# A change to a kernel

A Trainium2 kernel in raw Bass. Each change is traced through the code before it is run; then its result is given, and at the end why.

## The inputs

From the reference program:

~~~python
kernel_name = 'mk_perceiver_d1_seqx_r2_a373e8'
~~~

The reference program's inputs, by name, type and shape:

~~~text
x: float32 [8, 64, 512]
ctx_1024: float32 [8, 1601, 512]
mask_BxS2_if0: int32 [8, 1601]
L0_xattn_Wk: float32 [512, 512]
L0_xattn_bk: float32 [512]
L0_xattn_Wv: float32 [512, 512]
L0_xattn_bv: float32 [512]
L0_xattn_Wq: float32 [512, 512]
L0_xattn_bq: float32 [512]
L0_xattn_Woff: float32 [80, 512]
L0_xattn_boff: float32 [80]
L0_xattn_Wo: float32 [512, 512]
L0_xattn_bo: float32 [512]
L0_attn_log_A: float32 [512]
L0_attn_W_B: float32 [512, 512]
L0_attn_b_B: float32 [512]
L0_attn_W_C: float32 [512, 512]
L0_attn_b_C: float32 [512]
L0_attn_W_D: float32 [512, 512]
L0_attn_b_D: float32 [512]
L0_attn_log_dt: float32 [1]
L0_ffn_router_weight: float32 [16, 512]
L0_ffn_router_bias: float32 [16]
L0_ffn_w_gate: float32 [16, 256, 512]
L0_ffn_w_up: float32 [16, 256, 512]
L0_ffn_w_down: float32 [16, 512, 256]
~~~

## The kernel

This version passes the check below. Parts that the changes do not touch are left out, as marked.

~~~python
from contextlib import ExitStack
import numpy as np
import concourse.bass as bass
from concourse import mybir
P = 128
B, S, D, M = 8, 64, 512, 1601
T = B * S
NT = T // P
KC = D // P
H, NK = 16, 5
HD = D // H
NB = 13
DEAD = 32
E, I = 16, 256
EPS = 1e-5
MAGIC = 12582912.0
ALU = mybir.AluOpType
ACT = mybir.ActivationFunctionType
AX = mybir.AxisListType
F32 = mybir.dt.float32
F16 = mybir.dt.float16
I32 = mybir.dt.int32
C_BOFF, C_REF, C_BQ, C_BB, C_LOGA, C_DT, C_VLD, C_NEGP, C_N = 0, 2, 4, 8, 12, 16, 17, 18, 19
INPUTS = [
    ("x", (T, D), F32), ("ctx", (NB, P, B, KC, P), F32), ("mask", (P, B, 13), I32),
    ("wkv", (P, KC, 2 * D), F32), ("bkv", (1, 2 * D), F32), ("wq", (P, KC, D), F32),
    ("woff", (P, KC, 2, 104), F32), ("cols", (P, C_N), F32), ("loc", (1, T), F32),
    ("sel", (104, 40), F16), ("zsel", (P, 254), F32), ("bsel", (P, 64, P), F16),
    ("ident", (P, P), F32), ("vld", (NB, P, 1), F32), ("wo", (P, 8, D), F32),
    ("rows", (3, D), F32), ("wb", (P, KC, D), F32), ("wc", (P, KC, D), F32),
    ("wd", (P, KC, D), F32), ("rw", (P, KC, E), F32), ("rb", (1, E), F32),
    ("low", (1, 16 + 256), F32), ("wgu", (E, P, KC, 2 * I), F32), ("wdn", (E, P, 2, D), F32),
]
class Queue:
    def __init__(self, sem):
        self.sem, self.n, self.at, self.items, self.last = sem, 0, {}, [], None
    def do(self, fn, mark=None, wait=()):
        if mark:
            self.n += 1
            self.at[mark] = self.n
            self.last = mark
        self.items.append((fn, mark, wait))
def emit(q, eng, queues, dsem):
    seen = {}
    for fn, mark, wait in q.items:
        for w in wait:
            who, what = w.split(".", 1)
            sem, value = (dsem[what], 16) if who == "d" else (queues[who].sem, queues[who].at[what])
            if seen.get((who, what) if who == "d" else who, 0) < value:
                seen[(who, what) if who == "d" else who] = value
                eng.wait_ge(sem, value)
        ins = fn()
        if mark:
            ins.then_inc(q.sem, 1)
def program(nc, io, out):
    with ExitStack() as ctx:
        def sb(name, shape, dt=F32):
            return ctx.enter_context(nc.sbuf_tensor(name, shape, dt))
        def sem(name):
            return ctx.enter_context(nc.semaphore(name))
        acc_r = sb("acc_r", [P, 20480])
# ... lines 62 to 64 left out
        qm_r = sb("qm_r", [P, 4096])
        w_r = sb("w_r", [P, 5120])
        ix = sb("ix", [104, 2 * T])
        rp = sb("rp", [104, 2 * T], F16)
        bkv = sb("bkv", [P, 2 * D])
        sel = sb("sel", [104, 40], F16)
        cols = sb("cols", [P, C_N])
        ident = sb("ident", [P, P])
        mk = sb("mk", [P, B, 13], I32)
        ones = sb("ones", [P, P])
        zsel = sb("zsel", [P, 254])
        st6 = sb("st6", [P, NT, 6])
        st2 = sb("st2", [P, NT, 2])
        rstd = sb("rstd", [P, NT])
        small = sb("small", [P, 64])
        flagi = sb("flagi", [1, 1], I32)
        vcol = sb("vcol", [P, 1])
        tmpg = sb("tmpg", [P, 320])
        rbt = sb("rbt", [P, E])
        lowt = sb("lowt", [P, 272])
        comb = sb("comb", [P, NT, E])
        psum = ctx.enter_context(nc.psum_tensor("psum", [P, 8, 512], F32))
        def bank(i):
            return psum[:, i, :]
        acc = acc_r[:, :].rearrange("p (u c) -> p u c", c=320)
        kv = kv_r[:, :].rearrange("p (b e) -> p b e", b=B)
        wkv = wkv_r[:, :].rearrange("p (k e) -> p k e", k=KC)
        ctxt = ctx_r[:, :].rearrange("p (b k m) -> p b k m", b=B, k=KC)
        qm = qm_r[:, :].rearrange("p (t n) -> p t n", t=8)
        hat = w_r[:, :].rearrange("p (s r n) -> p s r n", s=2, r=10)
        def part(base, off, n):
            return base[:, off:off + n]
        def tile4(base, off):
            return part(base, off, 2048).rearrange("p (k n) -> p k n", k=4)
        xa, xna, xta, wq, qpt = (tile4(acc_r, 2048 * i) for i in range(5))
        woff = part(acc_r, 10240, KC * 208).rearrange("p (k g c) -> p k g c", k=KC, g=2)
        pos = [acc_r[0:104, 11264 + 1024 * i:12288 + 1024 * i] for i in range(4)]
        loct = acc_r[0:104, 15360:15872]
        bsel = kv_r[:, 0:4096].bitcast(F16).rearrange("p (u c) -> p u c", c=P)
        wo = kv_r[:, 4096:8192].rearrange("p (t n) -> p t n", t=8)
        sc = w_r[:, 0:320]
        ex = w_r[:, 320:640]
        mn = w_r[:, 640:704]
        sm = w_r[:, 704:768]
        rc = w_r[:, 768:832]
        at_hi = w_r[:, 1024:1184].bitcast(F16)
        at_lo = w_r[:, 1184:1344].bitcast(F16)
        ctxp = wkv_r[:, :].rearrange("p (t n) -> p t n", t=8)
        xr = tile4(ctx_r, 0)
        rowt = ctx_r[:, 2048:2048 + 3 * D].rearrange("p (r n) -> p r n", r=3)
        wb, wc = tile4(qm_r, 0), tile4(qm_r, 2048)
        wd = tile4(w_r, 2048)
        xn2, xt2, bu, coef, xs, xn3, xt3 = (tile4(acc_r, 2048 * i) for i in range(7))
        abar = small[:, 0:4]
        dtc = small[:, 4:5]
        rw = w_r[:, 0:KC * E].rearrange("p (k e) -> p k e", k=KC)
        silu = acc_r[:, 0:1024]
        hid = acc_r[:, 1024:2048].rearrange("p (i n) -> p i n", i=2)
        NW = 4
        wbufs = [kv_r[:, 0:3072], kv_r[:, 3072:6144], acc_r[:, 14336:17408], acc_r[:, 17408:20480]]
        rt = [acc_r[:, 4096 + 1024 * i:5120 + 1024 * i] for i in range(4)]
        Q = {k: Queue(sem("s_" + k)) for k in "vaps"}
        V, A, PE, SP = Q["v"], Q["a"], Q["p"], Q["s"]
        dsem = {}
        ve, ae, pe, sp = nc.vector, nc.scalar, nc.tensor, nc.sync
        s_out = sem("s_out")
        def load(name, dst, src, wait=()):
            dsem[name] = sem("d_" + name)
            SP.do(lambda: sp.dma_start(dst, src).then_inc(dsem[name], 16), wait=wait)
        auto = [0]
        def v(fn, mark=None, wait=()):
            if mark is None:
                auto[0] += 1
                mark = f"auto{auto[0]}"
            own = ("v." + V.last,) if V.last else ()
            V.do(fn, mark, own + tuple(wait))
        def vi(fn, mark, wait=()):
            V.do(fn, mark, wait)
        load("x", xa, io["x"].rearrange("(m p) d -> p m d", p=P))
        load("cols", cols[:, :], io["cols"])
        load("ident", ident[:, :], io["ident"])
        load("wq", wq, io["wq"])
        load("woff", woff, io["woff"])
        load("mask", mk[:, :, :], io["mask"])
        load("loc", loct, io["loc"].broadcast_to([104, T]))
        load("ctx0", ctxt, io["ctx"][0])
        load("wkv", wkv, io["wkv"])
        load("bkv", bkv[:, :], io["bkv"].broadcast_to([P, 2 * D]))
        load("sel", sel[:, :], io["sel"])
        load("zsel", zsel[:, :], io["zsel"])
        load("rb", rbt[:, :], io["rb"].broadcast_to([P, E]))
        load("low", lowt[:, :], io["low"].broadcast_to([P, 272]))
        def layernorm(tag, src, dst, wait):
            for m in range(NT):
                vi(lambda m=m: ve.bn_stats(st6[:, m, :], src[:, m, :]), f"{tag}.st{m}", wait)
            for m in range(NT):
                vi(lambda m=m: ve.bn_aggr(st2[:, m, :], st6[:, m, :]), f"{tag}.ag{m}", (f"v.{tag}.st{m}",))
            v(lambda: ve.tensor_scalar(rstd[:, :], st2[:, :, 1], EPS, None, ALU.add), f"{tag}.var")
            A.do(lambda: ae.activation(rstd[:, :], rstd[:, :], ACT.Sqrt), f"{tag}.sd", (f"v.{tag}.var",))
            v(lambda: ve.reciprocal(rstd[:, :], rstd[:, :]), f"{tag}.rs", (f"a.{tag}.sd",))
            for m in range(NT):
                vi(lambda m=m: ve.tensor_scalar(dst[:, m, :], src[:, m, :], st2[:, m, 0:1], rstd[:, m:m + 1],
                                                ALU.subtract, ALU.mult), f"{tag}.xn{m}", (f"v.{tag}.rs",))
        def transposed(tag, src, dst, base, wait):
            for k in range(KC):
                for m in range(NT):
                    PE.do(lambda k=k, m=m: pe.transpose(psum[:, base + k, m * P:(m + 1) * P],
                                                        src[:, m, k * P:(k + 1) * P], ident[:, :]),
                          f"{tag}.t{k}" if m == NT - 1 else None,
                          (f"v.{tag}.xn{m}", "d.ident") + tuple(wait))
            for k in range(KC):
                A.do(lambda k=k: ae.activation(dst[:, k, :], bank(base + k), ACT.Copy), f"{tag}.xt{k}",
                     (f"p.{tag}.t{k}",))
        def product(banks, lhs, rhs, n, mark, wait=(), rows=P, cols_=D):
            for k in range(n):
                PE.do(lambda k=k: pe.matmul(banks[0:rows, 0:cols_], lhs(k), rhs(k), start=(k == 0), stop=(k == n - 1)),
                      mark if k == n - 1 else None, wait if k == 0 else ())
        vi(lambda: ve.memset(ones[:, :], 1.0), "ones")
        layernorm("l1", xa, xna, ("d.x",))
# ... lines 184 to 202 left out
        def kv_proj(j):
            b, half = j // 2, j % 2
            product(bank(4 + j % 4), lambda k: ctxt[:, b, k, :], lambda k: wkv[:, k, half * D:(half + 1) * D], KC,
                    f"kv{j}", ("d.ctx0", "d.wkv", f"v.q{j}" if j < 4 else f"v.kv{j - 4}"))
        def kv_evac(j):
            b, half = j // 2, j % 2
            vi(lambda: ve.scalar_tensor_tensor(out=kv[:, b, half * D:(half + 1) * D],
                                               in0=bkv[:, half * D:(half + 1) * D], scalar=cols[:, C_VLD:C_VLD + 1],
                                               in1=bank(4 + j % 4), op0=ALU.mult, op1=ALU.add),
               f"kv{j}", (f"p.kv{j}", "d.bkv", "d.cols"))
# ... lines 213 to 216 left out
        steps = []
        def pstep(fn, mark=None, wait=()):
            steps.append((fn, mark, wait))
        msb = small[0:104, 16:24]
        inv = small[0:104, 24:32]
        def by_batch(ap):
            return ap.unsqueeze(1).unsqueeze(3).broadcast_to([104, 2, B, S])
        def four(ap):
            return ap.rearrange("p (g b q) -> p g b q", g=2, b=B)
        pstep(lambda: ve.tensor_scalar(msb, psum[0:104, 2, 0:B], -1.0, float(M - 1), ALU.mult, ALU.add), "len",
# ... lines 227 to 256 left out
        while steps or evacs:
            for _ in range(3):
                if steps:
                    fn, mark, wait = steps.pop(0)
                    v(fn, mark and "pos." + mark, tuple(wait) + ("d.cols",))
            if evacs and pos_at >= 1 or not steps:
                kv_evac(evacs.pop(0)) if evacs else None
# ... lines 264 to 270 left out
        def head_row(t, r):
            h = 2 * t + r // 5
            return h // 8, (h % 8) * 5 + r % 5
        def spread(t, half, c, slot):
            out_ = []
            for i, r in enumerate(range(*chunks[c])):
                g, row = head_row(t, r)
                out_.append(lambda i=i, g=g, row=row: pe.matmul(
                    psum[:, 2 * slot + i // 2, (i % 2) * 256:(i % 2) * 256 + 256],
                    sel[:, row:row + 1].broadcast_to([104, P]),
                    rp[:, g * T + half * 256:g * T + half * 256 + 256], start=True, stop=True))
            return out_
        def hat_abs(s, c, slot):
            r0, r1 = chunks[c]
            n = (r1 - r0) * 256
            src = psum[:, 2 * slot:2 * slot + 2, :].rearrange("p a n -> p (a n)")[:, 0:n]
            return ae.activation(hat[:, s, r0:r1, :].rearrange("p r n -> p (r n)"), src, ACT.Abs,
                                 bias=cols[:, C_NEGP:C_NEGP + 1])
        def hat_low(s, c):
            w = hat[:, s, chunks[c][0]:chunks[c][1], :]
            return ve.tensor_scalar(w, w, 1.0, 1.0, ALU.min, ALU.subtract)
        def sampled(t, half, bb, s, g):
            b = 4 * half + bb
            out_ = []
            for i in range(2):
                h = 2 * t + i
                out_.append(lambda i=i, h=h: pe.matmul(
                    psum[64 * i:64 * i + 64, g, 0:320], kv[:, b, h * 64:(h + 1) * 64],
                    hat[:, s, 5 * i:5 * i + 5, bb * S:(bb + 1) * S], start=True, stop=True))
            return out_
        def weighed(out_, t, b, g):
            return ve.tensor_tensor(out_.rearrange("p (k q) -> p k q", k=NK),
                                    psum[:, g, 0:320].rearrange("p (k q) -> p k q", k=NK),
                                    qm[:, t, b * S:(b + 1) * S].unsqueeze(1).broadcast_to([P, NK, S]), ALU.mult)
        def pe_spread(n, c):
            t, half = units[n]
            x = 3 * n + c
            fns = spread(t, half, c, x % 2)
            w = ("v.pos.rp", "d.sel", "v.flag") + ((f"a.hat{x - 2}",) if x >= 2 else ("a.l1.xt3",))
            for i, fn in enumerate(fns):
                PE.do(fn, f"sp{x}" if i == len(fns) - 1 else None, w)
        def pe_sample(n):
            t, half = units[n]
            for bb in range(4):
                y = 4 * n + bb
                w = (f"v.low{3 * n + 2}", "v.kv15") + ((f"v.g{y - 4}",) if y >= 4 else ())
                fns = sampled(t, half, bb, n % 2, 4 + y % 4)
                for i, fn in enumerate(fns):
                    PE.do(fn, f"g{y}" if i == 1 else None, w)
        NU = len(units)
# ... lines 321 to 340 left out
        g_ini = sem("g_ini")
        def rest(eng, who, body, first=None, last=None):
            def run():
                val = eng.value_load(flagi[0:1, 0:1], min_val=0, max_val=1)
                with eng.If(val):
                    if first:
                        first()
                    with eng.Fori(1, NB) as j:
                        body(j)
                        if who != "s":
                            eng.sem_inc(g_arr, 1)
                            eng.wait_ge(g_go[who], 1)
                            eng.sem_clear(g_go[who])
                        else:
                            eng.wait_ge(g_arr, 3)
                            for s in g_all:
                                eng.sem_clear(s)
                            for s in g_go.values():
                                eng.sem_inc(s, 1)
            return run
        def rest_sp(j):
            sp.dma_start(ctx_r[:, :], io["ctx"].rearrange("j p b k m -> j p (b k m)")[bass.DynSlice(j, 1), :, :]
                         .rearrange("a p n -> (a p) n")).then_inc(g_d, 16)
            sp.dma_start(vcol[:, :], io["vld"][bass.DynSlice(j, 1), :, :].rearrange("a p n -> (a p) n")).then_inc(g_d, 16)
            sp.wait_ge(g_d, 32)
        def rest_v(j):
            ve.tensor_scalar(t1g, ix[:, :], 66.0, -66.0, ALU.min, ALU.max).then_inc(g_rp, 1)
            ve.wait_ge(g_rp, 1)
            ve.tensor_copy(rp[:, :], t1g).then_inc(g_rp, 1)
            ve.wait_ge(g_rp, 2)
            ve.tensor_tensor(rp[64:104, :], t1g[64:104, :], rp[64:104, :], ALU.subtract).then_inc(g_rp, 1)
            ve.wait_ge(g_rp, 3)
            ve.tensor_scalar(ix[:, :], ix[:, :], -128.0, None, ALU.add).then_inc(g_rp, 1)
# ... lines 374 to 395 left out
        def rest_v_first():
            ve.tensor_scalar(ix[:, :], ix[:, :], float(DEAD + 1 - P - 64), None, ALU.add).then_inc(g_ini, 1)
            ve.wait_ge(g_ini, 1)
        def rest_a(j):
            for n in range(NU):
                for c in range(3):
                    x = 3 * n + c
                    ae.wait_ge(g_sp, x + 1)
                    if n >= 1:
                        ae.wait_ge(g_gp, 4 * n)
                    hat_abs(0, c, x % 2).then_inc(g_hat, 1)
        def rest_p(j):
            pe.wait_ge(g_d, 32)
            for j2 in range(16):
                b, half = j2 // 2, j2 % 2
                if j2 >= 4:
                    pe.wait_ge(g_kvv, j2 - 3)
                for k in range(KC):
                    mm = pe.matmul(bank(4 + j2 % 4), ctxt[:, b, k, :], wkv[:, k, half * D:(half + 1) * D],
                                   start=(k == 0), stop=(k == KC - 1))
                mm.then_inc(g_kvp, 1)
            pe.wait_ge(g_rp, 3)
            pe.wait_ge(g_kvv, 16)
            for n in range(NU):
                t, half = units[n]
                for c in range(3):
                    x = 3 * n + c
                    if x >= 2:
                        pe.wait_ge(g_hat, x - 1)
                    for fn in spread(t, half, c, x % 2):
                        mm = fn()
                    mm.then_inc(g_sp, 1)
                pe.wait_ge(g_low, 3 * n + 3)
                for bb in range(4):
                    y = 4 * n + bb
                    if y >= 4:
                        pe.wait_ge(g_gv, 2 * (y - 3))
                    for fn in sampled(t, half, bb, 0, 4 + y % 4):
                        mm = fn()
                    mm.then_inc(g_gp, 1)
        first_done = ("v.g63", "p.g63", "v.flag")
        SP.do(rest(sp, "s", rest_sp), wait=first_done)
        V.do(rest(ve, "v", rest_v, first=rest_v_first), wait=first_done)
        A.do(rest(ae, "a", rest_a), wait=first_done)
        PE.do(rest(pe, "p", rest_p), wait=first_done)
        vi(lambda: ve.memset(small[0:1, 40:41], 0.0), "rest")
        free = ("v.rest",)
# ... lines 443 to 449 left out
        for u in range(64):
            PE.do(lambda u=u: pe.matmul(psum[:, 0, 0:320], zsel[:, 126 - 2 * u:254 - 2 * u], acc[:, u, :],
                                        start=(u == 0), stop=(u == 63)), "score" if u == 63 else None,
                  ("v.rest", "d.zsel", "a.hat47"))
        def kq(ap):
            return ap.rearrange("p (k q) -> p k q", k=NK)
        def qk(ap):
            return ap.rearrange("p (k q) -> p q k", k=NK)
        def over_k(ap):
            return ap.unsqueeze(1).broadcast_to([P, NK, S])
        v(lambda: ve.tensor_copy(sc, psum[:, 0, 0:320]), None, ("p.score",))
# ... lines 461 to 468 left out
        v(lambda: ve.tensor_tensor(at_lo, ex, at_hi, ALU.subtract), "at")
        for u in range(64):
# ... lines 471 to 476 left out
            if u % 4 == 3:
                v(lambda u=u: ve.tensor_reduce(
                    wkv_r[:, (u - 3) * S:(u + 1) * S].rearrange("p (u q) -> p u q", u=4),
                    acc[:, u - 3:u + 1, :].rearrange("p u (k q) -> p u q k", k=NK), AX.X, ALU.add), f"ctx{u}")
        def add_row(r, dst, wait):
            vi(lambda: ve.tensor_tensor(dst, dst, rowt[:, r, :].unsqueeze(1).broadcast_to([P, NT, D]), ALU.add),
               f"row{r}", wait)
        add_row(0, xr, ("d.x2", "d.rows"))
        for m in range(NT):
# ... lines 486 to 495 left out
        for k in range(KC):
            v(lambda k=k: ve.tensor_copy(coef[:, k, :], abar[:, k:k + 1].broadcast_to([P, T])), None, ("a.abar",))
        v(lambda: ve.memset(coef.rearrange("p k (b t) -> p k b t", b=B)[:, :, :, 0:1], 0.0), "coef")
        for m in range(4):
            product(bank(m), lambda k, m=m: wb[:, k, m * P:(m + 1) * P], lambda k: xt2[:, k, :], KC, f"bu{m}",
                    ("a.l2.xt3", "d.wb", "v.x1.3"))
            v(lambda m=m: ve.tensor_scalar(bu[:, m, :], bank(m), cols[:, C_BB + m:C_BB + m + 1], dtc, ALU.add,
                                           ALU.mult), f"bu{m}", (f"p.bu{m}",))
            v(lambda m=m: ve.tensor_tensor_scan(xs[:, m, :], coef[:, m, :], bu[:, m, :], 0.0, ALU.mult, ALU.add),
              f"xs{m}")
        add_row(1, xr, ("v.l2.xn3",))
        v(lambda: ve.tensor_copy(small[:, 49:50], small[:, 48:49]))
        add_row(2, xr, ("v.row1",))
        for m in range(NT):
            for i in range(2 * KC):
                lhs, w, k = (xt2, wd, i) if i < KC else (xs, wc, i - KC)
                PE.do(lambda m=m, i=i, lhs=lhs, w=w, k=k: pe.matmul(
                    bank(4 + m), lhs[:, k, m * P:(m + 1) * P], w[:, k, :], start=(i == 0), stop=(i == 7)),
                    f"y{m}" if i == 7 else None, ("d.wd", "d.wc") if i < KC else (f"v.xs{k}",))
            v(lambda m=m: ve.tensor_tensor(xr[:, m, :], xr[:, m, :], bank(4 + m), ALU.add), f"x2.{m}", (f"p.y{m}",))
        load("rw", rw, io["rw"], ("v.at", "v.ctx63", "p.av63"))
        for e in range(E):
            w = wbufs[e % NW]
            wait = (f"p.gd{e - NW}",) if e >= NW else (("p.o3", "p.av63") if e < 2 else ("v.ctx63",))
            load(f"wgu{e}", w[:, 0:2048].rearrange("p (k n) -> p k n", k=KC), io["wgu"][e], wait)
            load(f"wdn{e}", w[:, 2048:3072].rearrange("p (i n) -> p i n", i=2), io["wdn"][e], wait)
        layernorm("l3", xr, xn3, ("v.x2.3",))
        transposed("l3", xn3, xt3, 0, ("v.bu3",))
        for m in range(NT):
            for k in range(KC):
                PE.do(lambda m=m, k=k: pe.matmul(psum[:, 4, m * E:(m + 1) * E], xt3[:, k, m * P:(m + 1) * P],
                                                 rw[:, k, :], start=(k == 0), stop=(k == 3)),
                      "route" if m == 3 and k == 3 else None, ("a.l3.xt3", "d.rw", "v.x2.3"))
        s0, s1, s2, s3 = rt
        scr = s0[:, 0:64]
        cho = s0[:, 64:128]
        prs = s0[:, 128:144 + 80]
        grp = s0[:, 256:272]
        gsel = s0[:, 272:288]
        mch = s0[:, 320:384]
        msel = s0[:, 384:448]
        wsum = s0[:, 448:452]
        A.do(lambda: ae.activation(scr, psum[:, 4, 0:64], ACT.Sigmoid), "scr", ("p.route", "v.xs3"))
        v(lambda: ve.tensor_tensor(cho.rearrange("p (m e) -> p m e", m=NT), scr.rearrange("p (m e) -> p m e", m=NT),
                                   rbt[:, :].unsqueeze(1).broadcast_to([P, NT, E]), ALU.add), None,
          ("a.scr", "d.rb", "p.y3"))
        c4 = cho.rearrange("p (g i) -> p g i", i=4)
        pr = s0[:, 128:224].rearrange("p (g j) -> p g j", j=6)
# ... lines 544 to 546 left out
        v(lambda: ve.tensor_reduce(grp, pr, AX.X, ALU.max))
        def ranked(val, n, rows, low, gt, ge, out_, keep):
            vv = val.rearrange("p (r i) -> p r i", i=n)
            other = vv.unsqueeze(2).broadcast_to([P, rows, n, n])
            mine = vv.unsqueeze(3).broadcast_to([P, rows, n, n])
            g4 = gt.rearrange("p (r i j) -> p r i j", r=rows, i=n)
            e4 = ge.rearrange("p (r i j) -> p r i j", r=rows, i=n)
            g3 = gt.rearrange("p (r c) -> p r c", r=rows)
            e3 = ge.rearrange("p (r c) -> p r c", r=rows)
            lw = low.unsqueeze(1).broadcast_to([P, rows, n * n])
            v(lambda: ve.tensor_tensor(g4, other, mine, ALU.is_gt))
            v(lambda: ve.tensor_tensor(e4, other, mine, ALU.is_equal))
            v(lambda: ve.tensor_tensor(e3, e3, lw, ALU.mult))
            v(lambda: ve.tensor_tensor(gt, gt, ge, ALU.add))
            v(lambda: ve.tensor_reduce(out_, g4, AX.X, ALU.add))
            v(lambda: ve.tensor_scalar(out_, out_, float(keep), None, ALU.is_lt))
        vi(lambda: ve.memset(small[:, 50:51], 0.0), "lowok", ("d.low",))
        ranked(grp, 4, NT, lowt[:, 0:16], s1[:, 0:64], s1[:, 64:128], gsel, 2)
        g3 = gsel.unsqueeze(2).broadcast_to([P, 16, 4])
        m3 = mch.rearrange("p (g i) -> p g i", i=4)
        v(lambda: ve.tensor_tensor(m3, c4, g3, ALU.mult))
        v(lambda: ve.tensor_scalar(gsel, gsel, 1.0, 1e9, ALU.subtract, ALU.mult))
        v(lambda: ve.tensor_tensor(m3, m3, g3, ALU.add))
        ranked(mch, E, NT, lowt[:, 16:272], s2, s3, msel, 4)
        v(lambda: ve.tensor_tensor(msel, msel, scr, ALU.mult))
        v(lambda: ve.tensor_reduce(wsum, msel.rearrange("p (m e) -> p m e", m=NT), AX.X, ALU.add))
        v(lambda: ve.tensor_scalar(wsum, wsum, 1e-20, None, ALU.add))
        v(lambda: ve.reciprocal(wsum, wsum))
        v(lambda: ve.tensor_scalar(wsum, wsum, 2.5, None, ALU.mult))
        v(lambda: ve.tensor_tensor(comb[:, :, :], msel.rearrange("p (m e) -> p m e", m=NT),
                                   wsum.unsqueeze(2).broadcast_to([P, NT, E]), ALU.mult), "comb")
        def weights(e):
            w = wbufs[e % NW]
            return w[:, 0:2048].rearrange("p (k n) -> p k n", k=KC), w[:, 2048:3072].rearrange("p (i n) -> p i n", i=2)
        def gate_up(e):
            gu, _ = weights(e)
            for i in range(4):
                product(bank(i), lambda k, i=i: gu[:, k, i * P:(i + 1) * P], lambda k: xt3[:, k, :], KC, f"gu{e}.{i}",
                        (f"d.wgu{e}",) + ((f"v.h{e - 1}",) if e else ("a.l3.xt3",)))
        def hidden(e):
            A.do(lambda: ae.activation(silu, psum[:, 0:2, :].rearrange("p a n -> p (a n)"), ACT.Silu), f"si{e}",
                 (f"p.gu{e}.1",) + ((f"v.h{e - 1}",) if e else ("p.l2.t3", "p.y3", "v.x2.3")))
            vi(lambda: ve.tensor_tensor(hid.rearrange("p i n -> p (i n)"), silu,
                                        psum[:, 2:4, :].rearrange("p a n -> p (a n)"), ALU.mult), f"h{e}",
               (f"a.si{e}", f"p.gu{e}.3") + ((f"p.gd{e - 1}",) if e else ("v.comb",)))
        def down(e):
            _, dn = weights(e)
            for m in range(NT):
                product(bank(4 + m), lambda k, m=m: hid[:, k, m * P:(m + 1) * P], lambda k: dn[:, k, :], 2,
                        f"gd{e}" if m == NT - 1 else f"gd{e}.{m}",
                        (f"d.wdn{e}", f"v.h{e}", f"v.e{e - 1}.{m}" if e else "a.scr"))
        def add_expert(e):
            for m in range(NT):
                vi(lambda m=m: ve.scalar_tensor_tensor(out=xr[:, m, :], in0=bank(4 + m), scalar=comb[:, m, e:e + 1],
                                                       in1=xr[:, m, :], op0=ALU.mult, op1=ALU.add), f"e{e}.{m}",
                   (f"p.gd{e}" if m == NT - 1 else f"p.gd{e}.{m}", f"v.e{e - 1}.{m}" if e else "v.comb"))
        gate_up(0)
        hidden(0)
        for e in range(E):
            down(e)
            if e + 1 < E:
                gate_up(e + 1)
            add_expert(e)
            if e + 1 < E:
                hidden(e + 1)
        for m in range(NT):
            SP.do(lambda m=m: sp.dma_start(out.rearrange("(m p) d -> p m d", p=P)[:, m, :], xr[:, m, :])
                  .then_inc(s_out, 16), wait=(f"v.e{E - 1}.{m}",))
        SP.do(lambda: sp.wait_ge(s_out, 16 * NT))
        block = ctx.enter_context(nc.Block())
        @block.sync
        def _(eng):
            emit(SP, eng, Q, dsem)
        @block.vector
        def _(eng):
            emit(V, eng, Q, dsem)
        @block.scalar
        def _(eng):
            emit(A, eng, Q, dsem)
        @block.tensor
        def _(eng):
            emit(PE, eng, Q, dsem)
def laid_out(a):
    def kt(w):
        return np.ascontiguousarray(w.T.reshape(KC, P, w.shape[0]).transpose(1, 0, 2))
    f = np.float32
    c = a["ctx_1024"]
    ring = np.zeros((B, NB * P, D), c.dtype)
    ring[:, 0:DEAD] = c[:, M - DEAD:]
    ring[:, DEAD + 1:M + 1] = c[:, :M - DEAD]
    ctx = ring.reshape(B, NB, P, KC, P).transpose(1, 4, 0, 3, 2)
    mask = np.zeros((B, P * 13), a["mask_BxS2_if0"].dtype)
    mask[:, :M] = a["mask_BxS2_if0"]
    wk, wv = a["L0_xattn_Wk"], a["L0_xattn_Wv"]
    wkv = np.stack([wk.reshape(H, HD, D), wv.reshape(H, HD, D)], 1).reshape(2 * D, D)
    bkv = np.stack([a["L0_xattn_bk"].reshape(H, HD), a["L0_xattn_bv"].reshape(H, HD)], 1).reshape(1, 2 * D)
    woff = np.zeros((2, 104, D), f)
    boff = np.zeros((2, 104), f)
    ref = np.zeros((2, 104), f)
    for g in range(2):
        for o in (0, 64):
            woff[g, o:o + 40] = a["L0_xattn_Woff"][40 * g:40 * g + 40]
            boff[g, o:o + 40] = a["L0_xattn_boff"][40 * g:40 * g + 40]
            ref[g, o:o + 40] = np.tile(np.arange(NK) - 3, 8)
# ... lines 651 to 669 left out
    for u in range(64):
        bsel[2 * u, u, 32:64] = 1
        bsel[2 * u + 1, u, 96:128] = 1
    wo = np.zeros((P, 8, D), f)
    wot = a["L0_xattn_Wo"].T.reshape(8, 2, HD, D)
    wo[32:64] = wot[:, 0].transpose(1, 0, 2)
    wo[96:128] = wot[:, 1].transpose(1, 0, 2)
    low4 = (np.arange(4)[None, :] < np.arange(4)[:, None]).astype(f)
    low16 = (np.arange(16)[None, :] < np.arange(16)[:, None]).astype(f)
    wg, wu = a["L0_ffn_w_gate"], a["L0_ffn_w_up"]
    wgu = np.concatenate([wg, wu], 1).transpose(0, 2, 1).reshape(E, KC, P, 2 * I).transpose(0, 2, 1, 3)
    wdn = a["L0_ffn_w_down"].transpose(0, 2, 1).reshape(E, 2, P, D).transpose(0, 2, 1, 3)
    return {
        "x": a["x"].reshape(T, D), "ctx": ctx, "mask": mask.reshape(B, P, 13).transpose(1, 0, 2), "wkv": kt(wkv),
        "bkv": bkv, "wq": kt(a["L0_xattn_Wq"]),
        "woff": woff.transpose(2, 0, 1).reshape(KC, P, 2, 104).transpose(1, 0, 2, 3), "cols": cols,
        "loc": np.tile(np.arange(S), B).astype(f)[None], "sel": sel, "zsel": zsel, "bsel": bsel,
        "ident": np.eye(P, dtype=f), "vld": vld, "wo": wo,
        "rows": np.stack([a["L0_xattn_bo"], a["L0_attn_b_C"], a["L0_attn_b_D"]]), "wb": kt(a["L0_attn_W_B"]),
        "wc": kt(a["L0_attn_W_C"]), "wd": kt(a["L0_attn_W_D"]), "rw": kt(a["L0_ffn_router_weight"]),
        "rb": a["L0_ffn_router_bias"][None], "low": np.concatenate([low4.ravel(), low16.ravel()])[None],
        "wgu": wgu, "wdn": wdn,
    }
def kernel(**inputs):
    import concourse.bacc as _bacc
    from concourse import mybir as _mybir
    from concourse.bass_utils import run_bass_kernel_spmd as _run
    nc = _bacc.Bacc("TRN2", target_bir_lowering=False, num_devices=1)
    data = laid_out({k: np.asarray(v) for k, v in inputs.items()})
    arrays, io = {}, {}
    for name, shape, dt in INPUTS:
        a = np.ascontiguousarray(data[name])
        assert a.shape == shape, (name, a.shape)
        arrays[f"in_{name}"] = a
        io[name] = nc.dram_tensor(f"in_{name}", shape, dt, kind="ExternalInput").ap()
    out = nc.dram_tensor("out_0", (T, D), F32, kind="ExternalOutput").ap()
    program(nc, io, out)
    r = _run(nc, [arrays], core_ids=[0])
    return r.results[0]["out_0"].reshape(B, S, D)
~~~

## The check

Each version is built for the chip and then run in the instruction-level simulator with its race detector on. The run must end, and the outputs must be finite and agree with the reference within bounds. A version can fail by a data race, a semaphore race, a deadlock, NaN or inf, wrong values, a read of memory that it has not written, or a refusal by the build. The simulator fills memory that was never written with NaN and refuses most reads of bytes that still belong to an earlier tile.

## Change 1, to the kernel above

~~~diff
--- before.py
+++ after.py
@@ -29,7 +29,8 @@
     ("ident", (P, P), F32), ("vld", (NB, P, 1), F32), ("wo", (P, 8, D), F32),
     ("rows", (3, D), F32), ("wb", (P, KC, D), F32), ("wc", (P, KC, D), F32),
     ("wd", (P, KC, D), F32), ("rw", (P, KC, E), F32), ("rb", (1, E), F32),
-    ("low", (1, 16 + 256), F32), ("wgu", (E, P, KC, 2 * I), F32), ("wdn", (E, P, 2, D), F32),
+    ("low", (1, 16 + 256), F32), ("ltri", (P, P), F32), ("iota", (1, T), F16),
+    ("tokc", (P, 5), F32), ("wgu", (E, P, KC, 2 * I), F32), ("wdn", (E, P, 2, D), F32),
 ]
 class Queue:
     def __init__(self, sem):
@@ -83,6 +84,9 @@
         rbt = sb("rbt", [P, E])
         lowt = sb("lowt", [P, 272])
         comb = sb("comb", [P, NT, E])
+        tokc = sb("tokc", [P, 5])
+        cnt = sb("cnt", [1, E], I32)
+        rows8 = sb("rows8", [P, 8], I32)
         psum = ctx.enter_context(nc.psum_tensor("psum", [P, 8, 512], F32))
         def bank(i):
             return psum[:, i, :]
@@ -118,15 +122,30 @@
         abar = small[:, 0:4]
         dtc = small[:, 4:5]
         rw = w_r[:, 0:KC * E].rearrange("p (k e) -> p k e", k=KC)
-        silu = acc_r[:, 0:1024]
-        hid = acc_r[:, 1024:2048].rearrange("p (i n) -> p i n", i=2)
+        xh = acc_r[:, 0:1024].bitcast(F16).rearrange("p (m d) -> p m d", m=NT)
+        xl = acc_r[:, 1024:2048].bitcast(F16).rearrange("p (m d) -> p m d", m=NT)
+        iota = acc_r[:, 2048:2304].bitcast(F16)
+        picks = [acc_r[:, 2304 + 256 * i:2560 + 256 * i].bitcast(F16).rearrange("p (m s) -> p m s", m=NT)
+                 for i in range(2)]
+        xg = acc_r[:, 3072:3584]
+        ltri = acc_r[:, 3584:3712]
+        ys = [acc_r[:, 8192 + 512 * i:8704 + 512 * i] for i in range(4)]
+        silu = w_r[:, 512:768]
+        hid = w_r[:, 768:1024]
+        hidt = w_r[:, 1024:1280]
+        rh = w_r[:, 1280:1408].bitcast(F16).rearrange("p (m e c) -> p m e c", m=NT, e=E)
+        posm = w_r[:, 1408:1472]
+        selc = w_r[:, 1472:1552].rearrange("p (m e) -> p m e", m=5)
+        lst = w_r[:, 1552:1556]
+        pad = w_r[:, 1556:1557]
+        wcol = w_r[:, 1557:1558]
         NW = 4
         wbufs = [kv_r[:, 0:3072], kv_r[:, 3072:6144], acc_r[:, 14336:17408], acc_r[:, 17408:20480]]
         rt = [acc_r[:, 4096 + 1024 * i:5120 + 1024 * i] for i in range(4)]
-        Q = {k: Queue(sem("s_" + k)) for k in "vaps"}
-        V, A, PE, SP = Q["v"], Q["a"], Q["p"], Q["s"]
+        Q = {k: Queue(sem("s_" + k)) for k in "vapsg"}
+        V, A, PE, SP, GP = Q["v"], Q["a"], Q["p"], Q["s"], Q["g"]
         dsem = {}
-        ve, ae, pe, sp = nc.vector, nc.scalar, nc.tensor, nc.sync
+        ve, ae, pe, sp, gp = nc.vector, nc.scalar, nc.tensor, nc.sync, nc.gpsimd
         s_out = sem("s_out")
         def load(name, dst, src, wait=()):
             dsem[name] = sem("d_" + name)
@@ -154,6 +173,7 @@
         load("zsel", zsel[:, :], io["zsel"])
         load("rb", rbt[:, :], io["rb"].broadcast_to([P, E]))
         load("low", lowt[:, :], io["low"].broadcast_to([P, 272]))
+        load("tokc", tokc[:, :], io["tokc"])
         def layernorm(tag, src, dst, wait):
             for m in range(NT):
                 vi(lambda m=m: ve.bn_stats(st6[:, m, :], src[:, m, :]), f"{tag}.st{m}", wait)
@@ -514,11 +534,6 @@
                     f"y{m}" if i == 7 else None, ("d.wd", "d.wc") if i < KC else (f"v.xs{k}",))
             v(lambda m=m: ve.tensor_tensor(xr[:, m, :], xr[:, m, :], bank(4 + m), ALU.add), f"x2.{m}", (f"p.y{m}",))
         load("rw", rw, io["rw"], ("v.at", "v.ctx63", "p.av63"))
-        for e in range(E):
-            w = wbufs[e % NW]
-            wait = (f"p.gd{e - NW}",) if e >= NW else (("p.o3", "p.av63") if e < 2 else ("v.ctx63",))
-            load(f"wgu{e}", w[:, 0:2048].rearrange("p (k n) -> p k n", k=KC), io["wgu"][e], wait)
-            load(f"wdn{e}", w[:, 2048:3072].rearrange("p (i n) -> p i n", i=2), io["wdn"][e], wait)
         layernorm("l3", xr, xn3, ("v.x2.3",))
         transposed("l3", xn3, xt3, 0, ("v.bu3",))
         for m in range(NT):
@@ -568,51 +583,200 @@
         v(lambda: ve.tensor_scalar(gsel, gsel, 1.0, 1e9, ALU.subtract, ALU.mult))
         v(lambda: ve.tensor_tensor(m3, m3, g3, ALU.add))
         ranked(mch, E, NT, lowt[:, 16:272], s2, s3, msel, 4)
+        sel0 = selc[:, 4, :]
+        m3e = msel.rearrange("p (m e) -> p m e", m=NT)
+        v(lambda: ve.memset(selc[:, 0, :], 0.0), None, ("p.y3", "p.bu3", "v.xs3"))
+        for m in range(NT):
+            v(lambda m=m: ve.tensor_tensor(selc[:, m + 1, :], selc[:, m, :], m3e[:, m, :], ALU.add),
+              "selc" if m == NT - 1 else None)
+        PE.do(lambda: pe.matmul(psum[:, 4, 64:128], ltri, msel, start=True, stop=False), None, ("v.selc", "d.ltri"))
+        PE.do(lambda: pe.matmul(psum[:, 4, 64:128], ones[:, :], selc[:, 0:4, :].rearrange("p m e -> p (m e)"),
+                                start=False, stop=True))
+        PE.do(lambda: pe.matmul(psum[:, 5, 0:E], ones[:, :], sel0, start=True, stop=True), "before")
+        v(lambda: ve.scalar_tensor_tensor(out=posm, in0=psum[:, 4, 64:128], scalar=1.0, in1=msel, op0=ALU.add,
+                                          op1=ALU.mult), None, ("p.before",))
+        v(lambda: ve.tensor_scalar(posm, posm, -1.0, None, ALU.add))
+        v(lambda: ve.tensor_copy(cnt[0:1, :], psum[0:1, 5, 0:E]), "cnt")
         v(lambda: ve.tensor_tensor(msel, msel, scr, ALU.mult))
         v(lambda: ve.tensor_reduce(wsum, msel.rearrange("p (m e) -> p m e", m=NT), AX.X, ALU.add))
         v(lambda: ve.tensor_scalar(wsum, wsum, 1e-20, None, ALU.add))
         v(lambda: ve.reciprocal(wsum, wsum))
         v(lambda: ve.tensor_scalar(wsum, wsum, 2.5, None, ALU.mult))
-        v(lambda: ve.tensor_tensor(comb[:, :, :], msel.rearrange("p (m e) -> p m e", m=NT),
-                                   wsum.unsqueeze(2).broadcast_to([P, NT, E]), ALU.mult), "comb")
+        v(lambda: ve.tensor_tensor(comb[:, :, :], m3e, wsum.unsqueeze(2).broadcast_to([P, NT, E]), ALU.mult), "comb")
+        v(lambda: ve.memset(rh[:, :, :, 3:4], 0.0))
+        v(lambda: ve.tensor_copy(rh[:, :, :, 0], tokc[:, 0:NT].unsqueeze(2).broadcast_to([P, NT, E])), None,
+          ("d.tokc",))
+        v(lambda: ve.tensor_copy(rh[:, :, :, 1], comb[:, :, :]))
+        v(lambda: ve.tensor_tensor(rh[:, :, :, 2], comb[:, :, :], rh[:, :, :, 1], ALU.subtract), "rh")
+        pD, pR, pG, pY, vP, vW, vX, vH, aX, aS, aT, aY, gS = (
+            sem("t_" + n) for n in ("pd", "pr", "pg", "py", "vp", "vw", "vx", "vh", "ax", "as", "at", "ay", "gs"))
+        gdma = sem("t_gdma")
         def weights(e):
             w = wbufs[e % NW]
             return w[:, 0:2048].rearrange("p (k n) -> p k n", k=KC), w[:, 2048:3072].rearrange("p (i n) -> p i n", i=2)
-        def gate_up(e):
+        def tiles(eng, own, per, head, tail):
+            def run():
+                n = [eng.value_load(cnt[0:1, e:e + 1], min_val=0, max_val=T) for e in range(E)]
+                head()
+                for e in range(E):
+                    per(e, 0)
+                    def level(i):
+                        if i == NT:
+                            tail(e, NT - 1)
+                            return
+                        with eng.If(n[e] > P * i):
+                            per(e, i)
+                            level(i + 1)
+                        with eng.Else():
+                            tail(e, i - 1)
+                            for s, k, lag in own:
+                                eng.wait_ge(s, k * (4 * e + i - lag))
+                            for s, k, lag in own:
+                                eng.sem_inc(s, k * (NT - i))
+                    level(1)
+            return run
+        def none(*_):
+            pass
+        def pe_rows(e, i):
+            pe.wait_ge(vH, 4 * e + i)
+            for c in range(2):
+                tr = pe.transpose(psum[:, 2, c * P:(c + 1) * P], hid[:, c * P:(c + 1) * P], ident[:, :])
+            tr.then_inc(pR, 1)
+        def pe_down(e, i, dn):
+            pe.wait_ge(aT, 4 * e + i)
+            for c in range(2):
+                mm = pe.matmul(bank(4), hidt[:, c * P:(c + 1) * P], dn[:, c, :], start=(c == 0), stop=(c == 1))
+            mm.then_inc(pY, 1)
+        def pe_tile(e, i):
+            t = 4 * e + i
+            first = t == 0
+            pk = picks[i % 2]
+            pe.wait_ge(vP, t + 1)
+            pe.wait_ge(vX, t)
+            pe.wait_ge(aX, t)
+            pe.wait_ge(vW, 4 * t)
+            for m in range(NT):
+                pe.matmul(psum[:, 1, 0:4], pk[:, m, :], rh[:, m, e, :], start=(m == 0), stop=(m == NT - 1))
+            for k in range(KC):
+                for j, part_ in enumerate((xh, xl)):
+                    for m in range(NT):
+                        mm = pe.matmul(psum[:, 0, k * P:(k + 1) * P], part_[:, m, k * P:(k + 1) * P], pk[:, m, :],
+                                       start=(j == 0 and m == 0), stop=(j == 1 and m == NT - 1))
+            mm.then_inc(pD, 1)
+            if not first:
+                pe_rows(e, i)
             gu, _ = weights(e)
-            for i in range(4):
-                product(bank(i), lambda k, i=i: gu[:, k, i * P:(i + 1) * P], lambda k: xt3[:, k, :], KC, f"gu{e}.{i}",
-                        (f"d.wgu{e}",) + ((f"v.h{e - 1}",) if e else ("a.l3.xt3",)))
-        def hidden(e):
-            A.do(lambda: ae.activation(silu, psum[:, 0:2, :].rearrange("p a n -> p (a n)"), ACT.Silu), f"si{e}",
-                 (f"p.gu{e}.1",) + ((f"v.h{e - 1}",) if e else ("p.l2.t3", "p.y3", "v.x2.3")))
-            vi(lambda: ve.tensor_tensor(hid.rearrange("p i n -> p (i n)"), silu,
-                                        psum[:, 2:4, :].rearrange("p a n -> p (a n)"), ALU.mult), f"h{e}",
-               (f"a.si{e}", f"p.gu{e}.3") + ((f"p.gd{e - 1}",) if e else ("v.comb",)))
-        def down(e):
-            _, dn = weights(e)
+            if i == 0:
+                pe.wait_ge(dsem[f"wgu{e}"], 16)
+            pe.wait_ge(vX, t + 1)
+            pe.wait_ge(aX, t + 1)
+            for k in range(KC):
+                mm = pe.matmul(bank(3), xg[:, k * P:(k + 1) * P], gu[:, k, :], start=(k == 0), stop=(k == KC - 1))
+            mm.then_inc(pG, 1)
+            if not first:
+                before = e if i else e - 1
+                pe.wait_ge(dsem[f"wdn{before}"], 16)
+                pe_down(e, i, weights(before)[1])
+        def pe_end():
+            pe_rows(E, 0)
+            pe_down(E, 0, weights(E - 1)[1])
+        def v_tile(e, i):
+            t = 4 * e + i
+            pk = picks[i % 2]
+            ve.wait_ge(pD, max(t - 1, 0) if i else t)
             for m in range(NT):
-                product(bank(4 + m), lambda k, m=m: hid[:, k, m * P:(m + 1) * P], lambda k: dn[:, k, :], 2,
-                        f"gd{e}" if m == NT - 1 else f"gd{e}.{m}",
-                        (f"d.wdn{e}", f"v.h{e}", f"v.e{e - 1}.{m}" if e else "a.scr"))
-        def add_expert(e):
-            for m in range(NT):
-                vi(lambda m=m: ve.scalar_tensor_tensor(out=xr[:, m, :], in0=bank(4 + m), scalar=comb[:, m, e:e + 1],
-                                                       in1=xr[:, m, :], op0=ALU.mult, op1=ALU.add), f"e{e}.{m}",
-                   (f"p.gd{e}" if m == NT - 1 else f"p.gd{e}.{m}", f"v.e{e - 1}.{m}" if e else "v.comb"))
-        gate_up(0)
-        hidden(0)
-        for e in range(E):
-            down(e)
-            if e + 1 < E:
-                gate_up(e + 1)
-            add_expert(e)
-            if e + 1 < E:
-                hidden(e + 1)
+                op = ve.tensor_scalar(pk[:, m, :], iota[:, i * P:(i + 1) * P], posm[:, m * E + e:m * E + e + 1], None,
+                                      ALU.is_equal)
+            op.then_inc(vP, 1)
+            ve.wait_ge(pD, t + 1)
+            ve.wait_ge(pG, t)
+            ve.tensor_copy(xg[:, 256:512], psum[:, 0, 256:512]).then_inc(vX, 1)
+            ve.wait_ge(gS, max(4 * (e - 1), 0))
+            ve.tensor_copy(lst, psum[:, 1, 0:4]).then_inc(vW, 1)
+            ve.wait_ge(vW, 4 * t + 1)
+            ve.tensor_scalar(pad, lst[:, 0:1], 0.0, tokc[:, 4:5], ALU.is_equal, ALU.mult).then_inc(vW, 1)
+            ve.tensor_tensor(wcol, lst[:, 1:2], lst[:, 2:3], ALU.add).then_inc(vW, 1)
+            ve.wait_ge(vW, 4 * t + 3)
+            j = 4 * (e % 2) + i
+            ve.scalar_tensor_tensor(out=rows8[:, j:j + 1], in0=lst[:, 0:1], scalar=-1.0, in1=pad, op0=ALU.add,
+                                    op1=ALU.add).then_inc(vW, 1)
+            ve.wait_ge(aS, t + 1)
+            ve.wait_ge(pR, t)
+            ve.scalar_tensor_tensor(out=hid, in0=silu, scalar=wcol, in1=psum[:, 3, 256:512], op0=ALU.mult,
+                                    op1=ALU.mult).then_inc(vH, 1)
+        def a_rows(e, i):
+            ae.wait_ge(pR, 4 * e + i)
+            ae.activation(hidt, psum[:, 2, 0:256], ACT.Copy).then_inc(aT, 1)
+        def a_down(e, i, y, ready):
+            ae.wait_ge(pY, 4 * e + i)
+            ae.wait_ge(gS, ready)
+            ae.activation(y, bank(4), ACT.Copy).then_inc(aY, 1)
+        def a_before(e, i):
+            if i == 0:
+                a_down(e, i, ys[2 + (e - 1) % 2], max(4 * (e - 2), 0))
+            else:
+                a_down(e, i, ys[(i - 1) % 2], 4 * e if i <= 2 else 4 * e + i - 2)
+        def a_tile(e, i):
+            t = 4 * e + i
+            ae.wait_ge(pD, t + 1)
+            ae.wait_ge(pG, t)
+            ae.activation(xg[:, 0:256], psum[:, 0, 0:256], ACT.Copy).then_inc(aX, 1)
+            if t:
+                a_rows(e, i)
+            ae.wait_ge(pG, t + 1)
+            ae.wait_ge(vH, t)
+            ae.activation(silu, psum[:, 3, 0:256], ACT.Silu).then_inc(aS, 1)
+            if t:
+                a_before(e, i)
+        def a_end():
+            a_rows(E, 0)
+            a_before(E, 0)
+        def g_scatter(y, e, i):
+            j = 4 * (e % 2) + i
+            gp.indirect_dma_start(out, bass.IndirectOffsetOnAxis(rows8[:, j:j + 1].bitcast(mybir.dt.uint32), 0), y,
+                                  None, bounds_check=T + P - 1, oob_is_err=True,
+                                  compute_op=ALU.add).then_inc(gdma, 16)
+            gp.wait_ge(gdma, 16)
+            gp.sem_clear(gdma)
+            gp.sem_inc(gS, 1)
+        def g_tile(e, i):
+            if i:
+                gp.wait_ge(aY, 4 * e + i)
+                gp.wait_ge(vW, 4 * (4 * e + i))
+                g_scatter(ys[(i - 1) % 2], e, i - 1)
+        def g_tail(e, last):
+            gp.wait_ge(aY, 4 * (e + 1))
+            gp.wait_ge(vW, 4 * (4 * e + last + 1))
+            g_scatter(ys[2 + e % 2], e, last)
         for m in range(NT):
             SP.do(lambda m=m: sp.dma_start(out.rearrange("(m p) d -> p m d", p=P)[:, m, :], xr[:, m, :])
-                  .then_inc(s_out, 16), wait=(f"v.e{E - 1}.{m}",))
-        SP.do(lambda: sp.wait_ge(s_out, 16 * NT))
+                  .then_inc(s_out, 16), wait=(f"v.x2.{m}",))
+        SP.do(lambda: sp.dma_start(out.rearrange("(m p) d -> p m d", p=P)[:, NT, :], xr[:, 0, :])
+              .then_inc(s_out, 16))
+        load("ltri", ltri, io["ltri"], ("p.y3",))
+        load("iota", iota, io["iota"].broadcast_to([P, T]), ("p.y3",))
+        for e in range(E):
+            w = wbufs[e % NW]
+            wait = () if e >= NW else (("p.o3", "p.av63") if e < 2 else ("v.ctx63",))
+            if e >= NW:
+                SP.do(lambda e=e: sp.wait_ge(pY, 4 * (e - NW + 1)))
+            load(f"wgu{e}", w[:, 0:2048].rearrange("p (k n) -> p k n", k=KC), io["wgu"][e], wait)
+            load(f"wdn{e}", w[:, 2048:3072].rearrange("p (i n) -> p i n", i=2), io["wdn"][e], wait)
+        A.do(lambda: ae.activation(xh.rearrange("p m d -> p (m d)"), xn3.rearrange("p m d -> p (m d)"), ACT.Copy),
+             "xh", ("v.l3.xn3", "p.y3"))
+        v(lambda: ve.tensor_tensor(xl.rearrange("p m d -> p (m d)"), xn3.rearrange("p m d -> p (m d)"),
+                                   xh.rearrange("p m d -> p (m d)"), ALU.subtract), "xl", ("a.xh", "p.y3"))
+        V.do(tiles(ve, [(vP, 1, 0), (vW, 4, 0), (vX, 1, 0), (vH, 1, 0)], v_tile, none, none),
+             wait=("v.xl", "d.iota"))
+        A.do(tiles(ae, [(aX, 1, 0), (aS, 1, 0), (aT, 1, 1), (aY, 1, 1)], a_tile, none, none), wait=("v.cnt", "a.xh", "v.xl"))
+        A.do(a_end)
+        PE.do(tiles(pe, [(pD, 1, 0), (pG, 1, 0), (pR, 1, 1), (pY, 1, 1)], pe_tile, none, none),
+              wait=("v.xl", "a.xh", "v.cnt"))
+        PE.do(pe_end)
+        GP.do(lambda: gp.wait_ge(s_out, 16 * (NT + 1)))
+        GP.do(tiles(gp, [(gS, 1, 0)], g_tile, none, g_tail), wait=("v.cnt",))
+        SP.do(lambda: sp.wait_ge(s_out, 16 * (NT + 1)))
+        SP.do(lambda: sp.wait_ge(gS, 4 * E))
         block = ctx.enter_context(nc.Block())
         @block.sync
         def _(eng):
@@ -626,6 +790,9 @@
         @block.tensor
         def _(eng):
             emit(PE, eng, Q, dsem)
+        @block.gpsimd
+        def _(eng):
+            emit(GP, eng, Q, dsem)
 def laid_out(a):
     def kt(w):
         return np.ascontiguousarray(w.T.reshape(KC, P, w.shape[0]).transpose(1, 0, 2))
@@ -688,6 +855,8 @@
         "rows": np.stack([a["L0_xattn_bo"], a["L0_attn_b_C"], a["L0_attn_b_D"]]), "wb": kt(a["L0_attn_W_B"]),
         "wc": kt(a["L0_attn_W_C"]), "wd": kt(a["L0_attn_W_D"]), "rw": kt(a["L0_ffn_router_weight"]),
         "rb": a["L0_ffn_router_bias"][None], "low": np.concatenate([low4.ravel(), low16.ravel()])[None],
+        "ltri": (p[:, None] < p[None, :]).astype(f), "iota": np.arange(T).astype(np.float16)[None],
+        "tokc": np.concatenate([p[:, None] + P * np.arange(NT)[None] + 1, p[:, None] + T + 1], 1).astype(f),
         "wgu": wgu, "wdn": wdn,
     }
 def kernel(**inputs):
@@ -702,7 +871,7 @@
         assert a.shape == shape, (name, a.shape)
         arrays[f"in_{name}"] = a
         io[name] = nc.dram_tensor(f"in_{name}", shape, dt, kind="ExternalInput").ap()
-    out = nc.dram_tensor("out_0", (T, D), F32, kind="ExternalOutput").ap()
+    out = nc.dram_tensor("out_0", (T + P, D), F32, kind="ExternalOutput").ap()
     program(nc, io, out)
     r = _run(nc, [arrays], core_ids=[0])
-    return r.results[0]["out_0"].reshape(B, S, D)
+    return r.results[0]["out_0"][0:T].reshape(B, S, D)
~~~

### Trace

1. Hunks in order.
 - INPUTS gains `ltri`, `iota`, `tokc`. SBUF gains `tokc`, `cnt`, `rows8` (under 150 bytes per partition).
 - New views of `acc_r`: `xh` 0:1024, `xl` 1024:2048, `iota` 2048:2304, `picks` 2304:2816, `xg` 3072:3584, `ltri` 3584:3712, `ys` 8192:10240.
 - New views of `w_r` lie in 512:1558. There is a new GpSimd queue.
 - The dense expert loop and its loads go. Routing adds prefix counts in banks 4 and 5, `posm`, `cnt` and `rh`.
 - A per-expert tiled loop uses banks 0 to 4, fourteen `t_` semaphores and scatter-add into `out`, now (640, 512).
 - `laid_out` adds three arrays; `kernel` cuts to the first T rows.

2. Who held the new bytes? `xn2` is 0:2048, `xt2` 2048:4096, `xs` 8192:10240, `xn3` 10240:12288. Last readers of `xt2` and `xs` are the y matmuls. `ltri` and `iota` load behind `p.y3`; `xh` and `xl` wait for `p.y3`; the tile loops of V, A and PE start behind `v.xl`. `rt` is 4096:8192 and the weight buffers start at 14336, so `xn3` survives until `xl`. In `w_r`, `rw` ends at 64 and `wd` starts at 2048; the `selc` memset waits for `p.y3`, behind the old attention readers. No overlap is live.

3. Are the counts right? `selc[:, m+1] = selc[:, m] + m3e[:, m]` fills five rows of 16, which is 1472:1552. The matmul with `ltri` (1 where k < m) gives earlier tokens of the block; `ones` with `selc[:, 0:4]` adds earlier blocks. `posm` is (position+1)*sel − 1: −1 when unselected, which no `iota` value equals. `cnt` takes the totals. `msel` is overwritten only after `posm` waited for `p.before`.

4. Are the list values exact? `rh` is 256 fp16 values in 128 words. Token ids are 1..512, exact in fp16; the weight is split into two fp16 parts. An empty slot gives 0, so `pad` is T+p+1 and the row T+p, from 512 to 639. A filled slot gives its token. `bounds_check=T + P - 1` is 639. Rows within one scatter are unique, as the Trainium skill's DMA page demands. Empty slots have zero x and zero weight, so they add 0.

5. Mathematics of a tile. `part_` as stationary and `pk` as moving give [d, slot] in bank 0, four column groups closed one after another, so a later `start` clearing bits destroys no open sum. `xg` against `gu` gives gate in 0:256 and up in 256:512 of bank 3. `hid` is transposed in two halves into bank 2, copied to `hidt`, and multiplied by `dn` into bank 4. The fp16 high and low parts keep x precise.

6. Semaphore counts, expert 0 with one tile. PE does `pD`, `pG` once; lagged `pR`, `pY` zero times. At i=1 the else branch waits 1,1,0,0 and adds 3 each: 4,4,3,3. Tile (1,0), t=4, makes `pR` and `pY` 4. With four tiles: 4,4,3,3 unpadded. Middle, e=7 with two tiles: `pY` is 29 after tile 1, plus 2 is 31, and tile (8,0) makes 32. Last: `pe_end` waits `vH` 64, then `aT` 64; `a_end` supplies `aT` and `aY` 64. V's `vW` is 4 per tile and padded by 4*(4−i). Each pad waits first for its own earlier increments, so no wait can be met by the wrong one.

7. Can the loop stall? At tile t PE needs `aX`, `vX` of t+1, given after `pD` t+1 and `pG` t. ACT then waits `pR` t, which PE gives before gate t, after `vH` t. ACT's silu needs `pG` t+1; V's `hid` needs `aS` t+1 and `pR` t; `pe_down` needs `aT` t. `a_down` for (e,1) needs `gS` 4e, whose last scatter needs `aY` 4e, given by tile (e,0) earlier on ACT. Weight load e=4 waits `pY` 4, reached in tile (1,0), which uses buffers already loaded. No cycle appears.

8. Reuse of buffers. `picks` for i of 1 or more waits `pD` t−1, covering tile t−2. `rows8` slot j repeats after two experts; `gS` 4(e−1) covers it. `ys[2+(e−1)%2]` waits 4(e−2) when storing expert e−1, covering expert e−3. At i=3, `ys[0]` waits `gS` 4e+1, after (e,0) was scattered. `silu` waits `vH` t; `hid` waits `pR` t; `xg` waits `pG` t.

9. Does PE overwrite bank 4 while ACT still reads it? `pe_down` never waits for `aY`. It waits `aT` t, and the `hidt` activation that gives it follows the previous bank-4 read on ACT. The Trainium skill's TensorE page gives ACT and DVE strict FIFO queues, and the later activation's completion supplies the edge if completion follows that FIFO. The same assumption covers the three unmarked `picks` writes before `vP`, and `wcol` being rewritten after `hid` read it. It is a smaller risk.

10. Is any bank shared by two engines at once? Bank 3: V reads 256:512 only after `aS`, so ordered. Bank 0: ACT runs `ae.activation(xg[:, 0:256], psum[:, 0, 0:256], ...)` and V runs `ve.tensor_copy(xg[:, 256:512], psum[:, 0, 256:512])`, both after `pD` t+1 and `pG` t, with nothing between them. The Trainium skill's PSUM page counts even two reads of one bank and quadrant as a collision on the chip. Both accesses are reads of disjoint columns, and the writes go to disjoint halves of `xg`. No bytes conflict, so a detector of unordered accesses to the same memory need not object; one that models bank collisions would. This stays open as the chief risk.

11. DRAM order. Five stores raise `s_out` to 80; GpSimd waits for 80 before any scatter. The fifth store reads `xr[:, 0, :]` behind SP's earlier `v.x2.0` wait and fills the padding rows. Each accumulating scatter waits 16 on `gdma`, clears it, then raises `gS`, so additions never overlap. SP ends on `gS` 64. The accumulate is issued from GpSimd, as required, and touches no PSUM.

12. Left open: `p` in `laid_out` sits in omitted lines, and `eng.Else()` and comparison of a loaded value rest on the builder. Sixteen loaded values per engine are held at once; the Trainium skill does not say the register limit.

13. Weighing: values, counts, reuse and DRAM order all close. The riskiest new data access is the scatter-add, closed by `gp.wait_ge(s_out, 16 * (NT + 1))` and `gp.wait_ge(gdma, 16)`. The likeliest failure would be the two simultaneous readers of bank 0, then a build limit. The forecast is a pass with that reservation.

Verdict before the run: it passes the check (chance of passing: 66 in 100).

### Result

The version failed with a data race.

~~~text
PsumBankConflict: PSUM bank conflict (core 0): DVE READ(psum) and the earlier Activation READ(psum) both use PSUM bank 0, partitions 0-31, and nothing orders them: the earlier instruction is Activation instruction #86 and engine DVE is only synchronized with Activation instructions through #85.
Prior Instruction I-3748 : ACT Activation wait:S[t_pg]>=0 out=[dt.float32@acc_r_set+3072:[[20480, 128], [1, 256]]] in=[dt.float32@psum_set:[[4096, 128], [1, 256]], 0, 1, 0] func=ActivationFunctionType.Copy  update:S[t_ax]++1
Current Instruction I-1552 : DVE TensorCopy wait:S[t_pg]>=0 out=[dt.float32@acc_r_set+3328:[[20480, 128], [1, 256]]] in=[dt.float32@psum_set+256:[[4096, 128], [1, 256]]]  update:S[t_vx]++1
~~~

## Trying a fix

Step 10 found it. The Activation read is ACT's copy into `xg[:, 0:256]`, #86; the DVE read is V's copy into `xg[:, 256:512]`, with DVE synchronized only through #85. Both waits show `t_pg` at 0, so this is the first tile. One copy must wait for the other.

~~~diff
--- before.py
+++ after.py
@@ -691,4 +691,5 @@
             ve.wait_ge(pD, t + 1)
             ve.wait_ge(pG, t)
+            ve.wait_ge(aX, t + 1)
             ve.tensor_copy(xg[:, 256:512], psum[:, 0, 256:512]).then_inc(vX, 1)
             ve.wait_ge(gS, max(4 * (e - 1), 0))
~~~

ACT's copy for tile t brings `aX` to t+1, skipped tiles being padded, so V reads bank 0 only afterwards. That copy needs `pD` t+1, `pG` t and ACT's earlier tiles, none of which needs V's tile t, so no cycle arises. The next `aX` increment follows `pG` t+1, hence `vX` t+1 and this wait. Later tiles and the scatter may still hide a fault. Chance of passing: 77 in 100.

The patched version failed with a semaphore race.

~~~text
SemaphoreRace: Pool (I-12032) drains, which waits for semaphore $156  to reach 400, the software DGE's count for the DMAs it queued on it, but the semaphore is at 0 after being decremented or cleared by Pool (I-11990) without a dma_reset: on hardware Pool is still waiting (dma_reset the semaphore before clearing it).
~~~

### A second try, on top of the first

The first fault is gone: the bank 0 conflict no longer stops the run, and another fault it had hidden shows. Pool's drain I-12032 waits for semaphore $156 to reach 400, which at 16 per scatter is 25 scatters, but finds 0. `g_scatter` raises `gdma` by 16, waits for 16 and runs `gp.sem_clear(gdma)` each time; this is the printed clear on Pool, likely I-11990 its last. The software DGE keeps a running count that the clear does not reset. The change added the clear because the number of earlier scatters is known only at run time. A repair needs waits of fixed value on uncleared semaphores. Within one expert, scatters run in order of `i`, so one semaphore per expert makes that value 16*(i + 1).

~~~diff
--- before.py
+++ after.py
@@ -611,5 +611,5 @@
         pD, pR, pG, pY, vP, vW, vX, vH, aX, aS, aT, aY, gS = (
             sem("t_" + n) for n in ("pd", "pr", "pg", "py", "vp", "vw", "vx", "vh", "ax", "as", "at", "ay", "gs"))
-        gdma = sem("t_gdma")
+        gdma = [sem(f"t_gdma{e}") for e in range(E)]
         def weights(e):
             w = wbufs[e % NW]
@@ -737,7 +737,6 @@
             gp.indirect_dma_start(out, bass.IndirectOffsetOnAxis(rows8[:, j:j + 1].bitcast(mybir.dt.uint32), 0), y,
                                   None, bounds_check=T + P - 1, oob_is_err=True,
-                                  compute_op=ALU.add).then_inc(gdma, 16)
-            gp.wait_ge(gdma, 16)
-            gp.sem_clear(gdma)
+                                  compute_op=ALU.add).then_inc(gdma[e], 16)
+            gp.wait_ge(gdma[e], 16 * (i + 1))
             gp.sem_inc(gS, 1)
         def g_tile(e, i):
~~~

Scatter (e, i) is preceded by exactly i scatters on `gdma[e]`, each awaited, so the wait still means this scatter has landed before `gS` rises and the next accumulate starts. Each semaphore ends at the count that was queued on it, which the drain can meet. Fifteen more semaphores are needed; with `gdma` at $156 and 34 loads after it, about 205 of 256 are likely taken. The output comparison may still fail, a smaller risk. Chance of passing: 82 in 100.

The patched version passed the check.

The passing run confirms both patches together: the bank conflict and the drain's complaint no longer appear; the patched version was not run on a chip. Both faults are cured; the overlap of ACT's and DVE's copies is given up.

The first try's "none of which needs V's tile t" is false: `pD` t+1 needs `vP` t+1 from that tile, raised before the new wait. The second try's "A repair needs waits of fixed value on uncleared semaphores" is too narrow: its message itself names another repair, a `dma_reset` before the clear, which was not run. `pe_end` still lacks a wait for the last `wdn` load.

## Why change 1 failed

The deciding rule is in the first message and in the Trainium skill's PSUM page: two engines on one bank and 32-partition quadrant must be ordered, reads against reads and disjoint columns included. Before the change, ACT read banks 0 and 1 in `hidden` and DVE read banks 2 and 3, after `a.si`.

A chip would be harmed whenever the reads overlap: that page measured the ScalarE-read with VectorE-read pair raising the error on every execute and mostly returning wrong data. This kernel on a chip: not run.

The second rule comes from the second message: a semaphore that the software DGE counts on must not be decremented or cleared without a `dma_reset`, because Pool's drain expects the total of all DMAs queued on it. Before the change the printed code had no GpSimd queue: `add_expert` added into `xr` on DVE, and the output stores went out on SP.

The trace in hindsight. Step 10 found the exact pair and cited the deciding rule, then left it open: "a detector of unordered accesses to the same memory need not object". It named both kinds of detector and did not settle which one the check uses. Step 13 then forecast a pass although step 10 had left bank 0 open. The missing order shows in the two identical waits alone, on every tile.

Step 11 read the wait, the clear and the raise of `gS` as one safe sequence, and step 13 called the scatter-add closed. The sequence does keep the additions apart. Neither step asked what else counts on `gdma`: the drain that the second run reported does.

Step 6 looked at `pe_end` only for its `vH` and `aT` counts, and step 7 did not look at its weights. It calls `pe_down(E, 0, weights(E - 1)[1])` with no wait in that function for the last expert's `wdn`. If that expert has one tile or none, no earlier PE wait names that load, so an unordered read is possible. No run reports it, and the patched version leaves it as it was. The semaphore counts recomputed from step 6 hold.

To carry over. When a change lets two of TensorE, ScalarE and VectorE access PSUM at once, as in an evacuation split between two engines, check that they keep to different banks or different 32-partition quadrants, or that a semaphore orders the two; disjoint columns and read-only access do not make one bank × quadrant safe. When it issues DMAs from GpSimd, check that nothing clears or decrements the semaphore they count on without a `dma_reset`.
